# A change to a kernel

A Trainium2 kernel in raw Bass. Each change is traced through the code before it is run; then its result is given, and at the end why.

## The inputs

From the reference program:

~~~python
kernel_name = 'mk_metaformer_d2_conv_nhwc768_r4_4c4161'
~~~

The reference program's inputs, by name, type and shape:

~~~text
x: float32 [8, 16, 16, 192]
L0_conv_qkv_w: float32 [576, 192]
L0_conv_qkv_b: float32 [576]
L0_conv_proj_w: float32 [192, 192]
L0_conv_proj_b: float32 [192]
L0_conv_rel_pos_h: float32 [27, 16]
L0_conv_rel_pos_w: float32 [27, 16]
L0_ffn_in_weight: float32 [768, 192]
L0_ffn_in_bias: float32 [768]
L0_ffn_out_weight: float32 [768, 192]
L1_conv_w1: complex64 [4, 48, 48]
L1_conv_b1: complex64 [4, 48]
L1_conv_w2: complex64 [4, 48, 48]
L1_conv_b2: complex64 [4, 48]
L1_conv_Wb: float32 [192, 192]
L1_conv_bb: float32 [192]
L1_ffn_gate_w: float32 [8, 192]
L1_ffn_w1: float32 [8, 192, 768]
L1_ffn_b1: float32 [8, 768]
L1_ffn_w2: float32 [8, 768, 192]
L1_ffn_b2: float32 [8, 192]
~~~

## The kernel

This version passes the check below. Parts that the changes do not touch are left out, as marked.

~~~python
from contextlib import ExitStack
import concourse.bass as bass
from concourse import mybir
F32 = mybir.dt.float32
BF16 = mybir.dt.bfloat16
I32 = mybir.dt.int32
ALU = mybir.AluOpType
ACT = mybir.ActivationFunctionType
X = mybir.AxisListType.X
ds = bass.ds
P = 128
NIMG = 8
SIDE = 16
TOK = SIDE * SIDE
NTOK = NIMG * TOK
NT = NTOK // P
D = 192
C = 96
# ... lines 19 to 21 left out
HD = 16
# ... lines 23 to 32 left out
HID = 768
HT = HID // P
FREQ = SIDE * (SIDE // 2 + 1)
FT = FREQ // 2
# ... lines 37 to 39 left out
FREE = NE * CAP
GROUPS = NT // 4
DX = D + 4
XB = 4
W1W = HT * P + HT // 2 * P + HT
BIG = -1.0e30
DOWN, UP = 122144, 181376
# ... lines 47 to 55 left out
def metaformer(nc, a, out):
    with ExitStack() as ctx:
# ... lines 58 to 63 left out
        ps = ctx.enter_context(nc.psum_tensor("ps", [P, 8, 512], F32))
# ... lines 65 to 68 left out
        xs_d = dram("xs_d", (FREE + P, DX))
        x = sb("x", [P, NT, D])
        ident = sb("ident", [P, P])
# ... lines 72 to 111 left out
        def memory(offset, end):
            pos = [offset]
            def place(name, shape, dt=F32):
                t = nc.alloc_sbuf_tensor_at(name, shape, dt, offset=pos[0])
                size = 4
                for n in shape[1:]:
                    size *= n
                pos[0] += -(-size // 32) * 32
                assert pos[0] <= end
                return t
            return place
        w1e = sb("w1e", [P, NE, W1W])
        w2e = sb("w2e", [P, NE, HT, D])
        b2e = sb("b2e", [P, NE, D])
        up = memory(UP, 229376)
        ao = up("ao", [C + 1, 2, NTOK])
        wproj = up("wproj", [C + 1, 2, D])
        win = up("win", [P, W1W])
        wout = up("wout", [P, HT, D])
        xt = up("xt", [C + 1, 2, 512])
        wb = up("wb", [C + 1, 2, D])
        dft = up("dft", [P, 2, 2 * FREQ])
        idft = up("idft", [FT, 2, 2, TOK])
        aw1 = up("aw1", [C, 2, 3, C])
        aw2 = up("aw2", [C, 2, 2, 2, C])
        ab1 = up("ab1", [C, 2, 2])
        ab2 = up("ab2", [FT, 4 * C])
        down = memory(DOWN, UP)
        xn = down("xn", [P, 4, D])
        xf = down("xf", [C, 2, 2, 2, FREQ])
        y1 = down("y1", [C, 2, 2, 2, FREQ])
# ... lines 143 to 148 stand in the diff
        rev = down("rev", [P, 4, NE])
        step128 = down("step128", [P, NE, 40])
# ... lines 151 to 157 stand in the diff
        rstd4 = down("rstd4", [P, 4])
        g = {n: down("g_" + n, [P, 4, NE]) for n in
             ("logit", "sub", "exp", "prob", "eq", "one1", "one2", "rest", "both", "tot", "cum", "slot", "t")}
        v4 = {n: down("v_" + n, [P, 4]) for n in ("max", "sum", "rsum", "m1", "k1", "m2", "k2", "den", "rden",
                                                  "w1", "w2", "s1", "s2")}
        v8 = {n: down("e_" + n, [P, NE]) for n in ("next", "cnt", "padded", "end")}
        next_i = down("next_i", [P, NE], I32)
        above = down("above", [P, NE, 40])
        ended = down("ended", [P, 40, NE])
        tile = {n: down("tile_" + n, [P, 40]) for n in ("ended", "begin", "used", "inside", "slot", "expert", "rev")}
# ... lines 168 to 178 stand in the diff
        ys = over_ht("ys", [P, 2, D])
        yb = over_ht("yb", [P, D])
        names = ("spare_ok x_in0 x_in1 x_in2 x_in3 ident_in rel_in w1_in w2_in w3_in "
                 "stat_ok aggr_ok var_ok sd_ok rstd_ok ones_ok zero_ok "
                 "n1 t1 xt1_ok q1_ps k1_ps v1_ps q1_ok k1_ok v1_ok k1_out0 k1_out1 q1_out kp_out "
                 "rel_ps relh_ok relw_ok rel_out0 rel_out1 low_ok k1_low q1_low c_low0 c_low1 "
                 "const_in lb0 lb1 lf0 lf1 v_pair "
                 "m_ps m_red m_turned m_row_ok m_in t_ps t_exp pv o_zero o_tr o_rec o_nrm o_ok o_out o_last0 o_last1 "
# ... lines 187 to 197 stand in the diff
        def keys_stored(eng):
            for k in range(2):
                eng.wait_ge(s[f"k1_out{k}"], 1 + 16 * 4 * (NIMG // 2))
            eng.wait_ge(s["kp_out"], 64)
        def rel_copies(eng, copy, r):
            kind = r % 2
            out_ = rels[:, kind, :].rearrange("p (b t) -> p b t", b=NIMG)
            for j in range(4):
                eng.wait_ge(s["rel_ps"], 4 * r + j + 1)
                bank = ps[0:84, 4 * kind + j, :]
                if kind == 0:
                    rows = bank.rearrange("p (r x) -> p r x", r=4)
                    n = NIMG * WS
                    copy(out_[:, :, 4 * WS * j:4 * WS * (j + 1)].rearrange("p b (r w) -> p r b w", r=4),
                         rows[:, :, 0:n].rearrange("p r (b w) -> p r b w", b=NIMG), "relh_ok")
                    copy(out_[:, :, MAINC + 8 * j:MAINC + 8 * (j + 1)].rearrange("p b (r w) -> p r b w", r=4),
                         rows[:, :, n:P].rearrange("p r (b w) -> p r b w", b=NIMG), "relh_ok")
                else:
                    cols = bank.rearrange("p (r b h) -> p r b h", r=4, b=NIMG)
                    full = out_[:, :, 0:MAINC].rearrange("p b (h w) -> p w b h", w=WS)
                    if j < 3:
                        copy(full[:, 4 * j:4 * j + 4], cols, "relw_ok")
                    else:
                        copy(full[:, 12:14], cols[:, 0:2], "relw_ok")
# ... lines 222 to 229 left out
        def _(sp):
            for name in from_one:
                sp.sem_inc(s[name], 1)
# ... lines 233 to 236 left out
            sp.dma_start(ident[:], a["ident"]).then_inc(s["ident_in"], 16)
# ... lines 238 to 248 left out
            sp.dma_start(xs_d[FREE:, :], a["free_rows"]).then_inc(s["free_in"], 16)
            with sp.Fori(0, NIMG // 2) as it:
                for u in range(2):
                    sp.wait_ge(s["k1_low"], 1 + 2 * it + u + 1)
                    for gq in range(2):
                        sp.dma_start(k_d[0][gq * C:(gq + 1) * C, ds(PAD0 + KBLK * u + it * (2 * KBLK), KBLK)],
                                     kst[:, u, gq, :]).then_inc(s[f"k1_out{u}"], 16)
                        sp.dma_start(k_d[1][gq * C:(gq + 1) * C, ds(PAD0 + KBLK * u + it * (2 * KBLK), KBLK)],
# ... lines 257 to 274 left out
            def load_pair(p, n, low, queries_keys=True, positions=True):
                Q, K = (qb, kb) if low else (qa, ka)
                for e in range(2):
                    r = e * HALF
                    sq = s[("lb" if low else "lf") + str(n)]
                    if queries_keys:
                        sp.dma_start(Q[r:r + HD, n, :], q_d[low][ds(HD * e + 2 * HD * p, HD), :]).then_inc(sq, 16)
                        sp.dma_start(K[r:r + HD, n, :], k_d[low][ds(HD * e + 2 * HD * p, HD), :]).then_inc(sq, 16)
                    if positions:
                        for kind in range(2):
                            sp.dma_start(Q[r + HD + WS * kind:r + HD + WS * (kind + 1), n, :],
                                         rel_d[low][kind][ds(WS * e + 2 * WS * p, WS), :]).then_inc(sq, 16)
# ... lines 287 to 347 left out
            for k in range(2):
                sp.wait_ge(s["o_ok"], 1 + 2 * (NPAIR - 1) + k + 1)
                for par in range(2):
                    for e in range(2):
                        r = HALF * par + 32 * e
                        rows = slice(C - 2 * HD + HD * e, C - HD + HD * e)
                        dst = ao[rows, 1, 4 * TOK * k:4 * TOK * (k + 1)].rearrange("p (q par t) -> p q par t", q=2, par=2)
# ... lines 355 to 359 left out
            for dst, name in ((gate, "gate"), (tri, "tri"), (rev, "rev"), (step128, "step128"),
                              (scan0, "scan0"), (first_slot, "first_slot"), (places, "places")):
# ... lines 362 to 367 left out
            sp.dma_start(out[0:NT].rearrange("t p d -> p t d"), x[:]).then_inc(s["res_out"], 16)
            sp.dma_start(out[NT], a["free_rows"][:, 0:D]).then_inc(s["res_out"], 16)
            sp.wait_ge(s["g_run"], GROUPS + 1)
            for e in range(NE):
                first = sp.value_load(next_i[0:1, e:e + 1], min_val=0, max_val=FREE - P)
                sp.dma_start(xs_d[ds(first, P), :], a["free_rows"]).then_inc(s["free_in"], 16)
            def first_slot_of(j):
                return sp.value_load(tile_slot[0:1, ds(j, 1)], min_val=0, max_val=FREE)
            def load_rows(j, b, first=None):
                if first is None:
                    first = first_slot_of(j)
                sp.dma_start(xs[:, b, :], xs_d[ds(first, P), :]).then_inc(s[f"xs_in{b}"], 16)
            sp.wait_ge(s["g_tab"], 2)
            firsts = [first_slot_of(j) for j in range(XB)]
            sp.wait_ge(s["free_in"], 16 * (NE + 1))
            sp.wait_ge(s["sc"], 16 * 2 * NT)
# ... lines 384 to 386 left out
            with sp.Fori(0, rounds) as it:
                for u in range(XB):
                    sp.wait_ge(s["e_ys"], 1 + XB * it + u + 1)
                    load_rows(XB * it + XB + u, u)
            for j in range(XB * (rounds + 1), NTILE):
                sp.wait_ge(s["e_ys"], 1 + j - XB + 1)
                load_rows(j, j % XB)
        @block.gpsimd
        def _(pool):
# ... lines 396 to 412 left out
            def values(p, nbuf):
                for lo, hi, rows in ((0, 2 * NIMG, 98), (2 * NIMG, 3 * NIMG + 1, P)):
                    nc.gpsimd.tensor_copy(
                        vp[0:rows, nbuf, lo:hi, :, 0:HD],
                        v_all[0:rows, lo:hi, ds(p * 32, 32)].rearrange("p k (e d) -> p k e d", e=2)
# ... lines 418 to 426 left out
                pool.wait_ge(s["ones_ok"], lates[0])
            keys_stored(pool)
            pool.wait_ge(s["q1_out"], 64)
            for k in range(2):
                pool.wait_ge(s[f"rel_out{k}"], 64)
            late_op(nc.gpsimd.memset(ao[C:C + 1, :, :], 1.0))
            late_op(nc.gpsimd.memset(xt[C:C + 1, :, :], 1.0))
            for dst, name in ((wproj, "wproj"), (wb, "wb")):
                nc.gpsimd.dma_start(dst[0:C], a[name][0:C]).then_inc(s["w2_in"], 16)
                nc.gpsimd.dma_start(dst[C:C + 1], a[name][C:C + 1]).then_inc(s["w2_in"], 16)
            for dst, name in ((win, "win"), (wout, "wout"), (dft, "dft"), (idft, "idft"), (ab1, "ab1")):
                nc.gpsimd.dma_start(dst[:], a[name]).then_inc(s["w2_in"], 16)
            nc.gpsimd.dma_start(aw1[:, :, 0:2, :], a["aw1"]).then_inc(s["w2_in"], 16)
            nc.gpsimd.dma_start(aw2[:, :, 0, :, :], a["aw2"]).then_inc(s["w2_in"], 16)
            nc.gpsimd.dma_start(aw2[:, :, 1, 1, :], a["aw2"][:, :, 0, :]).then_inc(s["w2_in"], 16)
            nc.gpsimd.dma_start(ab2[:], a["ab2"].broadcast_to([FT, 4 * C])).then_inc(s["w2_in"], 16)
            pool.wait_ge(s["w2_in"], 16 * 13)
            late_op(nc.gpsimd.tensor_scalar(aw1[:, :, 2, :], aw1[:, :, 1, :], -1.0, None, ALU.mult))
            late_op(nc.gpsimd.tensor_scalar(aw2[:, :, 1, 0, :], aw2[:, :, 0, 1, :], -1.0, None, ALU.mult))
            with pool.Fori(0, NPAIR // 2 - 1) as it:
                for nbuf in range(2):
                    pool.wait_ge(s["pv"], 1 + 10 * it + 5 * nbuf + 5)
                    values(2 * it + 2 + nbuf, nbuf)
            for k in range(2):
# ... lines 451 to 466 stand in the diff
                pool.wait_ge(s["e_ys"], 1 + j + 1)
                if j:
                    pool.wait_ge(s["added"], 16 * j)
                nc.gpsimd.indirect_dma_start(
                    acc, bass.IndirectOffsetOnAxis(ap=place_i[:, j % 2:j % 2 + 1], axis=0), ys[:, j % 2, :], None,
                    compute_op=ALU.add).then_inc(s["added"], 16)
            pool.wait_ge(s["added"], 16 * NTILE)
        @block.scalar
        def _(act):
            def copy(dst, src, done):
                nc.scalar.activation(dst, src, ACT.Copy).then_inc(s[done], 1)
            prepared = [0]
            def prepare(func):
                prepared[0] += 1
                nc.scalar.activation(spare[:, prepared[0]:prepared[0] + 1], spare[:, 0:1], func)
            act.wait_ge(s["spare_ok"], 1)
            prepare(ACT.Sqrt)
            parts = [0]
            def deviation(lo, hi):
                parts[0] += 1
                act.wait_ge(s["var_ok"], parts[0])
                nc.scalar.activation(rstd[:, lo:hi], rstd[:, lo:hi], ACT.Sqrt).then_inc(s["sd_ok"], 1)
            act.wait_ge(s["zero_ok"], 4)
            deviation(0, 4)
# ... lines 491 to 493 left out
            def queries(i, u, first):
                act.wait_ge(s["q1_ps"], i + 1)
                copy(qt[:, :, ds(first, TOK)], ps[0:C, 2, :].rearrange("p (g t) -> p g t", g=2), "q1_ok")
            turned_image(0, 0)
            deviation(4, NT)
            with act.Fori(0, NIMG // 2 - 1) as it:
# ... lines 500 to 530 left out
            with act.Fori(0, NPAIR // 2 - 1) as it:
# ... lines 532 to 543 left out
            def gelus(it):
                for m in range(HT):
                    act.wait_ge(s["h_ps"], it * (HT // 2) + m // 2 + 1)
                    if m == 0:
                        act.wait_ge(s["f_ps"], 1 + it * 2)
                    nc.scalar.activation(ht[:, m, :], ps[:, 2 + m % 4, :], ACT.Gelu,
                                         bias=win[:, W1W - HT + m:W1W - HT + m + 1]).then_inc(s["h_ok"], 1)
            def spectrum(it, chunks=(0, 1)):
                for k in [2 * c + i for c in chunks for i in range(2)]:
                    act.wait_ge(s["a_x"], 1 + it * 4 + k + 1)
                    copy(xf[:, k // 2, k % 2, :, :].rearrange("p r f -> p (r f)"), ps[0:C, 2 + k, 0:2 * FREQ], "a_xf")
            def rectified(it):
                for k in range(4):
                    act.wait_ge(s["a_p1"], it * 4 + k + 1)
                    nc.scalar.activation(y1[:, k // 2, k % 2, :, :].rearrange("p i f -> p (i f)"),
                                         ps[0:C, 2 + k, 0:2 * FREQ], ACT.Relu,
# ... lines 560 to 570 left out
            def mixing(it):
                spectrum(it, (0,))
                root(it - 1)
                act.wait_ge(s["a_out"], 1 + it * 2)
                turned_tokens(it + GROUPS)
# ... lines 576 to 586 left out
            for it in range(GROUPS - 1):
                gelus(it)
                turned_hidden(it + 1)
            gelus(GROUPS - 1)
# ... lines 591 to 594 left out
            turned_tokens(GROUPS)
            spectrum(0)
            rectified(0)
            with act.Fori(1, GROUPS - 1) as it:
                mixing(it)
            mixing(GROUPS - 1)
            root(GROUPS - 1)
            turned_rows(GROUPS - 1)
            prepare(ACT.Exp)
            exponentials(GROUPS - 1)
            prepare(ACT.Gelu)
            def gelu(j, u):
                act.wait_ge(s["e_h"], j + 1)
                for m in range(HT):
                    nc.scalar.activation(hts[:, u, m, :], ps[:, 1 + 2 * u + m % 2, m // 2 * P:(m // 2 + 1) * P],
                                         ACT.Gelu, bias=wst[:, u, W1W - HT + m:W1W - HT + m + 1]).then_inc(s["e_g"], 1)
# ... lines 611 to 616 left out
            with act.Fori(0, (NTILE - 3) // XB) as it:
# ... lines 618 to 624 left out
        def _(dve):
            def stats(t):
                nc.vector.bn_stats(stat[:, ds(t, 1), :], x[:, ds(t, 1), :]).then_inc(s["stat_ok"], 1)
            mvf = mv[:].rearrange("p t k -> p (t k)")
            def normal(dst, t):
                return nc.vector.tensor_scalar(dst, x[:, ds(t, 1), :], mvf[:, ds(t * 2, 1)], rstd[:, ds(t, 1)],
                                               ALU.subtract, ALU.mult)
# ... lines 632 to 661 left out
            def keys_values(i, u, outs, t2):
# ... lines 663 to 669 left out
                nc.vector.tensor_copy(v_all[0:98, ds(t2, 2), :],
                                      ps[0:98, 5, 0:2 * D].rearrange("p (k d) -> p k d", k=2)).then_inc(s["v1_ok"], 1)
                dve.wait_ge(s["v1_ps"], t2 + 2)
                nc.vector.tensor_copy(v_all[:, ds(i + 2 * NIMG, 1), :], ps[:, 6:7, 0:D]).then_inc(s["v1_ok"], 1)
            with dve.Fori(0, NIMG // 2 - 1) as it:
# ... lines 675 to 758 left out
            def carry_wait():
                nc.vector.tensor_copy(carry4[:], ident[0:1, 0:1])
            def onto_residual(t, bank, made, group_tile=None):
                xi = x[:, ds(t, 2), :]
# ... lines 763 to 767 left out
                for k in range(2):
                    if group_tile is None:
                        stats(t + k)
                    else:
                        nc.vector.bn_stats(st4[:, group_tile + k, :], x[:, ds(t + k, 1), :]).then_inc(s["n_stat"], 1)
# ... lines 773 to 791 left out
            with dve.Fori(0, GROUPS - 1) as it:
# ... lines 793 to 797 left out
            dve.wait_ge(s["t4"], 1 + GROUPS)
            normals(0)
            residual("f_ps", NT // 2, GROUPS - 1)
            variances(3, NT - 4, NT, 1e-6)
            inv_std(NT - 4, NT)
            def biases(it):
                for k in range(4):
                    dve.wait_ge(s["a_p2"], it * 4 + k + 1)
                    nc.vector.tensor_tensor(y2[:, k // 2, k % 2, :], ps[0:FT, 2 + k, 0:4 * C], ab2[:], ALU.add
                                            ).then_inc(s["a_y2"], 1)
            tt, red = nc.vector.tensor_tensor, nc.vector.tensor_reduce
            chain = [0]
            def link(group, ins):
                chain[0] += 1
                ins.then_inc(s["gchain"], 1)
                dve.wait_ge(s["gchain"], LINKS * group + chain[0])
            def per8(v):
                return v.unsqueeze(2).broadcast_to([P, 4, NE])
            def flat(v):
                return v[:].rearrange("p t e -> p (t e)")
            def by_expert(v):
                return flat(v).rearrange("p (e t) -> p e t", e=NE)
            def mixed(it):
                for k in range(2):
                    dve.wait_ge(s["a_out"], 1 + it * 2 + k + 1)
                    onto_residual(it * 4 + 2 * k, 6 + k, NT + it * 2 + k, 2 * k)
                dve.wait_ge(s["n_stat"], 4 * it + 4)
                carry_wait()
                for k in range(4):
# ... lines 827 to 843 stand in the diff
                link(group, red(v4["max"][:], g["logit"][:], X, ALU.max))
                link(group, tt(g["sub"][:], g["logit"][:], per8(v4["max"][:]), ALU.subtract))
                dve.wait_ge(s["g_exp"], group + 1)
                link(group, red(v4["sum"][:], g["exp"][:], X, ALU.add))
                link(group, nc.vector.reciprocal(v4["rsum"][:], v4["sum"][:]))
                link(group, tt(g["prob"][:], g["exp"][:], per8(v4["rsum"][:]), ALU.mult))
                def pick(p_, m, k_, one):
                    link(group, red(v4[m][:], g[p_][:], X, ALU.max))
                    link(group, tt(g["eq"][:], g[p_][:], per8(v4[m][:]), ALU.is_equal))
                    link(group, tt(g["t"][:], g["eq"][:], rev[:], ALU.mult))
                    link(group, red(v4[k_][:], g["t"][:], X, ALU.max))
                    link(group, tt(g[one][:], rev[:], per8(v4[k_][:]), ALU.is_equal))
                pick("prob", "m1", "k1", "one1")
                link(group, nc.vector.scalar_tensor_tensor(g["rest"][:], g["one1"][:], -2.0, g["prob"][:],
                                                           ALU.mult, ALU.add))
                pick("rest", "m2", "k2", "one2")
                tt(g["both"][:], g["one1"][:], g["one2"][:], ALU.add).then_inc(s["g_both"], 1)
                link(group, tt(v4["den"][:], v4["m1"][:], v4["m2"][:], ALU.add))
                link(group, nc.vector.tensor_scalar(v4["den"][:], v4["den"][:], 1e-9, None, ALU.add))
# ... lines 863 to 872 stand in the diff
                link(group, nc.vector.tensor_tensor_scan(flat(g["cum"]), scan0[:].rearrange("p e t -> p (e t)"),
                                                         flat(g["tot"]), 0.0, ALU.mult, ALU.add))
                link(group, tt(flat(g["t"]), flat(g["cum"]), flat(g["tot"]), ALU.subtract))
                link(group, tt(g["slot"][:], by_expert(g["t"]).rearrange("p e t -> p t e"),
                               v8["next"][:].unsqueeze(1).broadcast_to([P, 4, NE]), ALU.add))
                link(group, tt(g["slot"][:], g["slot"][:],
                               ps[:, 1, 0:4 * NE].rearrange("p (t e) -> p t e", e=NE), ALU.add))
# ... lines 880 to 886 stand in the diff
                token_rows(it - 1)
                if more:
                    dve.wait_ge(s["a_x"], 1 + it * 4 + 4)
                    normals(it + 1)
                choices(it - 1)
                biases(it)
                slots(it - 1)
                mixed(it)
            dve.wait_ge(s["w2_in"], 16 * 13)
            dve.wait_ge(s["moe_in"], 16 * 7)
            nc.vector.tensor_copy(v8["next"][:], first_slot[:])
            dve.wait_ge(s["a_x"], 1 + 4)
# ... lines 899 to 910 stand in the diff
                ins.then_inc(s["tchain"], 1)
                dve.wait_ge(s["tchain"], steps[0])
            dve.wait_ge(s["g_run"], GROUPS)
            nc.vector.tensor_copy(next_i[:], v8["next"][:]).then_inc(s["g_run"], 1)
            step(tt(v8["cnt"][:], v8["next"][:], first_slot[:], ALU.subtract))
            step(tt(above[:], v8["cnt"][:].unsqueeze(2).broadcast_to([P, NE, 40]), step128[:], ALU.is_gt))
            step(red(v8["padded"][:], above[:], X, ALU.add))
            step(nc.vector.tensor_scalar(v8["padded"][:], v8["padded"][:], float(P), None, ALU.mult))
            step(nc.vector.tensor_tensor_scan(v8["end"][:], ones[:, 0:NE], v8["padded"][:], 0.0, ALU.mult, ALU.add))
            ends = v8["end"][:].unsqueeze(1).broadcast_to([P, 40, NE])
            step(tt(ended[:], ends, step128[:].rearrange("p e j -> p j e"), ALU.is_le))
            step(red(tile["ended"][:], ended[:], X, ALU.add))
            step(nc.vector.tensor_scalar(tile["expert"][:], tile["ended"][:], float(NE - 1), None, ALU.min))
            nc.vector.tensor_copy(texp_i[:], tile["expert"][:]).then_inc(s["g_tab"], 1)
            step(tt(ended[:], ended[:], ends, ALU.mult))
            step(red(tile["begin"][:], ended[:], X, ALU.max))
            step(tt(tile["inside"][:], step128[:, 0, :], tile["begin"][:], ALU.subtract))
            step(nc.vector.tensor_scalar(tile["used"][:], tile["ended"][:], float(NE), None, ALU.is_lt))
            step(tt(tile["inside"][:], tile["inside"][:], tile["used"][:], ALU.mult))
            step(nc.vector.scalar_tensor_tensor(tile["slot"][:], tile["ended"][:], float(CAP), tile["inside"][:],
                                                ALU.mult, ALU.add))
            nc.vector.tensor_copy(tile_slot[:], tile["slot"][:]).then_inc(s["g_tab"], 1)
            step(nc.vector.tensor_scalar(tile["rev"][:], tile["expert"][:], -1.0, float(NE), ALU.mult, ALU.add))
            dve.wait_ge(s["g_tab"], 2)
            dve.wait_ge(s["w3_in"], 16 * (2 * NE + 1))
            def weights(j, u, gelus):
                e = dve.value_load(texp_i[0:1, ds(j, 1)], min_val=0, max_val=NE - 1)
                if gelus is not None:
                    dve.wait_ge(s["e_g"], gelus)
                nc.vector.tensor_copy(wst[:, u, :], w1e[:, ds(e, 1), :].rearrange("p o w -> p (o w)")
                                      ).then_inc(s["e_wc"], 1)
            def result(j, b, u, adds):
                e = dve.value_load(texp_i[0:1, ds(j, 1)], min_val=0, max_val=NE - 1)
                dve.wait_ge(s["e_y"], j + 1)
                nc.vector.tensor_tensor(yb[:], ps[:, 5, 0:D], b2e[:, ds(e, 1), :].rearrange("p o d -> p (o d)"),
# ... lines 946 to 949 left out
                nc.vector.scalar_tensor_tensor(wrow[:, 0:1], xs[:, b, D + 3:D + 4], tile["rev"][:, ds(j, 1)],
                                               xs[:, b, D + 2:D + 3], ALU.is_equal, ALU.mult).then_inc(s["e_wd"], 1)
                dve.wait_ge(s["e_wd"], j + 1)
                tt(wrow[:, 1:2], wrow[:, 0:1], xs[:, b, D + 1:D + 2], ALU.add).then_inc(s["e_w"], 1)
                dve.wait_ge(s["e_w"], j + 1)
                nc.vector.tensor_scalar(ys[:, u, :], yb[:], wrow[:, 1:2], None, ALU.mult).then_inc(s["e_ys"], 1)
            for j in range(2):
                weights(j, j, None)
            for j in range(XB):
                weights(j + 2, j % 2, HT * (j + 1))
                result(j, j, j % 2, j - 1 if j >= 2 else None)
            with dve.Fori(1, NTILE // XB) as it:
                for u in range(XB):
                    weights(XB * it + u + 2, u % 2, HT * (XB * it + u + 1))
                    result(XB * it + u, u, u % 2, XB * it + u - 1)
            for j in range(XB * (NTILE // XB), NTILE):
                if j + 2 < NTILE:
                    weights(j + 2, j % 2, HT * (j + 1))
                result(j, j % XB, j % 2, j - 1)
        @block.tensor
        def _(pe):
# ... lines 971 to 976 left out
            def turn_image(i, u, first=False):
# ... lines 978 to 980 left out
                for k in range(2):
                    for c in range(2):
                        last = nc.tensor.transpose(ps[0:C, u, c * TOK + k * P:c * TOK + (k + 1) * P],
                                                   xn1[:, u, k, c * C:(c + 1) * C], ident[:])
# ... lines 985 to 1006 left out
            with pe.Fori(0, NIMG // 2 - 1) as it:
# ... lines 1008 to 1071 left out
            def max_turn(p, n):
                pe.wait_ge(s["m_red"], 20 * p + 20)
                pe.wait_ge(s["m_row_ok"], 2 * p)
                for q in range(2):
                    nc.tensor.transpose(ps[0:16, MAX_BANKS[2], 98 * q:98 * q + 98], negm[0:98, n, 16 * q:16 * q + 16],
                                        ident[0:98, 0:98])
                nc.tensor.transpose(ps[0:8, MAX_BANKS[2], 2 * P:3 * P], nege[:, n, :], ident[:]).then_inc(s["m_turned"], 1)
# ... lines 1079 to 1172 left out
            def project(i, bank):
                for k in range(2):
                    last = two(ps[:, bank, k * D:(k + 1) * D], lambda c: ao[:, c, ds(i * TOK + k * P, P)],
                               lambda c: wproj[:, c, :])
                last.then_inc(s["p_ps"], 1)
            def turn(src):
                for c in range(2):
                    for k in range(4):
                        last = nc.tensor.transpose(ps[0:C, c, k * P:(k + 1) * P], src[:, k, c * C:(c + 1) * C], ident[:])
# ... lines 1182 to 1187 left out
            for i in range(NIMG):
                if i % 4 == 0:
                    pe.wait_ge(s[f"o_last{i // 4}"], 64)
                if i >= 4:
                    pe.wait_ge(s["res"], 1 + i - 3)
                project(i, 2 + i % 4)
            def tokens_normal(group):
                pe.wait_ge(s["n4"], group * 4 + 4)
            def turn_hidden(src):
                for c in range(2):
                    for k in range(4):
                        last = nc.tensor.transpose(ps[:, c, k * P:(k + 1) * P], src[:, k, 64 * c:64 * c + P], ident[:])
                last.then_inc(s["t4"], 1)
            def hidden_layer(it):
                pe.wait_ge(s["xt4_ok"], it * 2 + 2)
                for i in range(HT // 2):
                    if i == 2:
                        pe.wait_ge(s["h_ok"], it * HT + 2)
                    banks = [2 + (2 * i + q) % 4 for q in range(2)]
                    for q in range(2):
                        m = 2 * i + q
                        mm(ps[:, banks[q], :], win[:, m * P:(m + 1) * P], xh[:, 1 - q, :], start=True, stop=False)
                    for q in range(2):
                        half = (HT + i) * P
# ... lines 1212 to 1222 stand in the diff
            tokens_normal(0)
            turn_hidden(xn)
# ... lines 1225 to 1239 stand in the diff
                    c, i = k // 2, k % 2
                    for q in range(2):
                        last = mm(ps[0:C, 2 + k, 0:2 * FREQ], xn[:, 2 * i + q, c * C:(c + 1) * C], dft[:, q, :],
                                  start=(q == 0), stop=(q == 1))
                    last.then_inc(s["a_x"], 1)
            def mix(k):
                for c in range(2):
                    rows = C + c
                    mm(ps[:, 6 + k // 2, (k % 2) * D:(k % 2 + 1) * D], xt[0:rows, c, k * P:(k + 1) * P],
                       wb[0:rows, c, :], start=(c == 0), stop=False)
            def first_layer(it, c):
                for part in range(2):
                    k = 2 * c + part
                    if part == 0:
                        pe.wait_ge(s["a_xf"], it * 4 + 2 * c + 2)
                    dst = ps[0:C, 2 + k, 0:2 * FREQ]
                    mm(dst, aw1[:, c, part, :], xf[:, c, :, 0, :], start=True, stop=False)
                    mm(dst, aw1[:, c, (2, 0)[part], :], xf[:, c, :, 1, :], start=False, stop=True).then_inc(s["a_p1"], 1)
            def second_layer(it):
                pe.wait_ge(s["xt4_ok"], 2 * GROUPS + it * 2 + 2)
                pe.wait_ge(s["res"], 1 + NT + it * 2)
                for k in (0, 2):
                    mix(k)
                pe.wait_ge(s["a_y1"], it * 4 + 4)
                for k in range(4):
                    i, f = k // 2, k % 2
                    for c in range(2):
                        for r in range(2):
                            last = mm(ps[0:FT, 2 + k, c * 2 * C:(c + 1) * 2 * C], y1[:, c, r, i, f * FT:(f + 1) * FT],
                                      aw2[:, c, r, :, :], start=(r == 0), stop=(r == 1))
                    last.then_inc(s["a_p2"], 1)
            def inverse(it, i):
                for k in (2 * i, 2 * i + 1):
                    q = k % 2
                    if q == 0:
                        pe.wait_ge(s["a_y2"], 1 + it * 4 + 2 * i + 2)
                    else:
                        mix(k)
                    for f in range(2):
                        for r in range(2):
                            last = mm(ps[:, 6 + i, q * D:(q + 1) * D], idft[:, f, r, q * P:(q + 1) * P],
                                      y2[:, i, f, :].rearrange("p (c r d) -> p c r d", c=2, r=2)[:, :, r, :],
# ... lines 1282 to 1292 stand in the diff
                for k in range(4):
                    for c in range(2):
                        last = mm(ps[:, 0, k * NE:(k + 1) * NE], xtm[:, c, k * P:(k + 1) * P], gate[:, c, :],
                                  start=(c == 0), stop=(c == 1))
                last.then_inc(s["g_ps"], 1)
            def ranks(group):
                pe.wait_ge(s["g_both"], group + 1)
                both = g["both"][:].rearrange("p t e -> p (t e)")
                mm(ps[:, 1, 0:4 * NE], tri[:], both, start=True, stop=True).then_inc(s["g_rank"], 1)
                mm(ps[:, 1, 4 * NE:8 * NE], ones[:], both, start=True, stop=True).then_inc(s["g_rank"], 1)
            def mixing(it, more):
                forward(it)
                first_layer(it, 0)
                pe.wait_ge(s["xt4_ok"], 2 * GROUPS + it * 2 + 2)
                turn_rows(it - 1)
                first_layer(it, 1)
                gates(it - 1)
                second_layer(it)
                ranks(it - 1)
                inverse(it, 0)
                if more:
                    tokens_normal(GROUPS + 1 + it)
                    pe.wait_ge(s["g_slot"], 2 * it)
                    turn(xn)
                inverse(it, 1)
            pe.wait_ge(s["h_ok"], GROUPS * HT)
            pe.wait_ge(s["moe_in"], 16 * 7)
            pe.wait_ge(s["xz"], 1)
            forward(0)
            first_layer(0, 0)
            first_layer(0, 1)
            second_layer(0)
            inverse(0, 0)
# ... lines 1326 to 1335 stand in the diff
            pe.wait_ge(s["w3_in"], 16 * (2 * NE + 1))
            def turn_x(j, u, loaded):
                pe.wait_ge(s[f"xs_in{u}"], loaded)
                pe.wait_ge(s["e_xt"], j)
                for c in range(2):
                    last = nc.tensor.transpose(ps[:, 0, c * P:(c + 1) * P], xs[:, u, 64 * c:64 * c + P], ident[:])
                last.then_inc(s["e_t"], 1)
            def first(j, u, gelus):
                pe.wait_ge(s["e_wc"], j + 1)
                pe.wait_ge(s["e_xt"], j + 1)
                if gelus is not None:
                    pe.wait_ge(s["e_g"], gelus)
                def hidden(m):
                    return ps[:, 1 + 2 * u + m % 2, m // 2 * P:(m // 2 + 1) * P]
                for m in range(HT):
                    mm(hidden(m), wst[:, u, m * P:(m + 1) * P], xst[:, 1 - m % 2, :], start=(m < 2), stop=False,
                       skip_group_check=True)
                for m in range(HT):
                    r = slice(64 * (m % 2), 64 * (m % 2) + 64)
                    half = (HT + m // 2) * P
                    last = mm(hidden(m), wst[r, u, half:half + P], xst[r, m % 2, :], start=False, stop=True,
                              skip_group_check=True)
                last.then_inc(s["e_h"], 1)
            def second(j, u):
                e = pe.value_load(texp_i[0:1, ds(j, 1)], min_val=0, max_val=NE - 1)
                pe.wait_ge(s["e_g"], HT * (j + 1))
                pe.wait_ge(s["e_ys"], 1 + j)
                for k in range(HT):
                    last = mm(ps[:, 5, 0:D], hts[:, u, k, :], w2e[:, ds(e, 1), k, :], start=(k == 0), stop=(k == HT - 1))
# ... lines 1365 to 1371 left out
            with pe.Fori(0, (NTILE - 3) // XB) as it:
                for u in range(XB):
                    j = XB * it + u + 2
                    first(j, u % 2, HT * (XB * it + u + 1))
                    turn_x(XB * it + u + 3, (u + 3) % XB, it * 16 + 16 * (1 + (u + 3) // XB))
                    second(XB * it + u + 1, (u + 1) % 2)
            first(NTILE - 1, (NTILE - 1) % 2, HT * (NTILE - 2))
            second(NTILE - 2, (NTILE - 2) % 2)
            second(NTILE - 1, (NTILE - 1) % 2)
def constants():
# ... lines 1382 to 1409 left out
    spec = np.fft.rfftn(eye, axes=(1, 2), norm="ortho").reshape(TOK, FREQ)
    dft = np.concatenate([spec.real, spec.imag], 1)[order].astype(np.float32)
    fe = np.eye(FREQ).reshape(FREQ, SIDE, SIDE // 2 + 1)
    inv = [np.fft.irfftn(fe * z, s=(SIDE, SIDE), axes=(1, 2), norm="ortho").reshape(FREQ, TOK)[:, order]
# ... lines 1414 to 1418 left out
    free_rows = np.zeros((P, DX), np.float32)
    free_rows[:, D] = NTOK + np.arange(P)
    return {
        "ident": np.eye(P, dtype=np.float32),
        "kconst": kconst, "qconst": qconst,
        "dft": dft.reshape(2, P, 2 * FREQ).transpose(1, 0, 2),
# ... lines 1425 to 1430 left out
        "places": np.arange(NTOK, dtype=np.float32).reshape(NT, P).T,
# ... lines 1432 to 1445 left out
def packed(w, b):
    import numpy as np
    cols = w.reshape(D, HT, P)
    full = [cols[64:, m] if m % 2 == 0 else cols[:P, m] for m in range(HT)]
    half = [np.concatenate([cols[:64, m], cols[P:, m + 1]]) for m in range(0, HT, 2)]
    return np.concatenate(full + half + [b.reshape(HT, P).T], 1)
# ... lines 1452 to 1458 left out
def layout(v):
# ... lines 1460 to 1469 left out
    arr["wout"] = v["L0_ffn_out_weight"].reshape(HT, P, D).transpose(1, 0, 2)
# ... lines 1471 to 1473 left out
    w1, w2 = parts(np.ascontiguousarray(v["L1_conv_w1"])), parts(np.ascontiguousarray(v["L1_conv_w2"]))
    arr["aw1"], arr["aw2"] = (
        np.stack([np.stack([diagonal(w[2 * c:2 * c + 2, :, :, r]) for r in range(2)], 1) for c in range(2)], 1)
        for w in (w1, w2))
# ... lines 1478 to 1482 left out
    arr["w2e"] = v["L1_ffn_w2"].reshape(NE, HT, P, D).transpose(2, 0, 1, 3)
# ... lines 1484 to 1499 left out
~~~

## The check

Each version is built for the chip and then run in the instruction-level simulator with its race detector on. The run must end, and the outputs must be finite and agree with the reference within bounds. A version can fail by a data race, a semaphore race, a deadlock, NaN or inf, wrong values, a read of memory that it has not written, or a refusal by the build. The simulator fills memory that was never written with NaN and refuses most reads of bytes that still belong to an earlier tile.

## Change 1, to the kernel above

~~~diff
--- before.py
+++ after.py
@@ -143,6 +143,9 @@
         y2 = down("y2", [FT, 2, 2, 4 * C])
         ht = down("ht", [P, HT, 512])
         xh = down("xh", [P, 2, 512])
+        xh_at = DOWN + 4 * (4 * D + 2 * 4 * 2 * FREQ + 16 * C + HT * 512)
+        over_xh = memory(xh_at, xh_at + 4 * 2 * 512)
+        ht_end = memory(xh_at - 2 * 4 * 4 * DX, xh_at)
         gate = down("gate", [C, 2, NE])
         tri = down("tri", [P, P])
         ones = down("ones", [P, P])
@@ -151,7 +154,7 @@
         scan0 = down("scan0", [P, NE, 4])
         first_slot = down("first_slot", [P, NE])
         places = down("places", [P, NT])
-        slot_i = [down(f"slot_i{k}", [P, 2, 4], I32) for k in range(2)]
+        slot_i = [down(f"slot_i{k}", [P, 2, 4], I32) for k in range(GROUPS)]
         place_i = down("place_i", [P, 2], I32)
         st4 = down("st4", [P, 4, 6])
         mv4 = down("mv4", [P, 4, 2])
@@ -168,11 +171,12 @@
         tile_slot = down("tile_slot_i", [P, 40], I32)
         texp_i = down("texp_i", [P, 40], I32)
         wrow = down("wrow", [P, 2])
-        rows = [down(f"rows{k}", [P, 4, DX]) for k in range(2)]
+        rows3 = down("rows3", [P, 4, DX])
         carry4 = down("carry4", [1, 1])
         xtm = down("xtm", [C, 2, 512])
         xst = down("xst", [P, 2, P])
-        over_ht = memory(DOWN + 4 * 4 * D, DOWN + 4 * (4 * D + 2 * 4 * 2 * FREQ + 2 * 4 * 2 * FREQ + 16 * C + HT * 512))
+        rows = [over_xh("rows0", [P, 4, DX])] + [ht_end(f"rows{k}", [P, 4, DX]) for k in (1, 2)] + [rows3]
+        over_ht = memory(DOWN + 4 * 4 * D, xh_at - 2 * 4 * 4 * DX)
         xs = over_ht("xs", [P, XB, DX])
         wst = over_ht("wst", [P, 2, W1W])
         hts = over_ht("hts", [P, 2, HT, P])
@@ -187,11 +191,11 @@
                  "ao_in p_ps res n4 t4 xt4_ok h_ps h_ok f_ps "
                  "a_x a_xf a_p1 a_y1 a_p2 a_y2 a_out moe_in xz "
                  "n_stat n_aggr n_var n_sd n_inv g_n g_t g_xt g_ps gchain g_exp g_both g_col g_rank g_run g_slot g_tab sc "
-                 "scattered tchain free_in res_out "
+                 "tchain free_in res_out "
                  "xs_in0 xs_in1 xs_in2 xs_in3 e_t e_xt e_wc e_h e_g e_y e_yb e_place e_wd e_w e_ys added")
         s = {n: sem(n) for n in names.split()}
         from_one = ("xt1_ok q1_ok k1_ok k1_low v1_ok t1 k1_out0 k1_out1 o_ok t_exp pv o_out res t4 f_ps "
-                    "a_x a_y2 a_out scattered e_ys").split()
+                    "a_x a_y2 a_out e_ys").split()
         block = ctx.enter_context(nc.Block())
         def rel_done(eng, r):
             eng.wait_ge(s[("relh_ok", "relw_ok")[r % 2]], (8, 5)[r % 2] * (r // 2 + 1))
@@ -451,16 +455,13 @@
                 pool.wait_ge(s[f"o_last{k}"], 64)
             nc.gpsimd.memset(ones[:], 1.0).then_inc(s["xz"], 1)
             for group in range(GROUPS):
-                last = group == GROUPS - 1
                 pool.wait_ge(s["g_slot"], 2 * group + 2)
                 pool.wait_ge(s["g_col"], 4 * group + 4)
                 for t in range(4):
                     for k in range(2):
                         nc.gpsimd.indirect_dma_start(
-                            xs_d[:, :], bass.IndirectOffsetOnAxis(ap=slot_i[last][:, k, t:t + 1], axis=0),
-                            rows[last][:, t, :], None).then_inc(s["sc"], 16)
-                pool.wait_ge(s["sc"], 128 * (group + 1))
-                pool.sem_inc(s["scattered"], 1)
+                            xs_d[:, :], bass.IndirectOffsetOnAxis(ap=slot_i[group][:, k, t:t + 1], axis=0),
+                            rows[group][:, t, :], None).then_inc(s["sc"], 16)
             pool.wait_ge(s["res_out"], 32)
             acc = out.rearrange("t p d -> (t p) d")
             for j in range(NTILE):
@@ -827,17 +828,15 @@
                     nc.vector.bn_aggr(mv4[:, k, :], st4[:, k, :]).then_inc(s["n_aggr"], 1)
                 dve.wait_ge(s["n_aggr"], 4 * it + 4)
                 nc.vector.tensor_scalar(rstd4[:], mv4[:, :, 1], 1e-5, None, ALU.add).then_inc(s["n_var"], 1)
-            def token_rows(group, last=False):
+            def token_rows(group):
                 dve.wait_ge(s["n_sd"], group + 1)
                 nc.vector.reciprocal(rstd4[:], rstd4[:]).then_inc(s["n_inv"], 1)
-                if not last:
-                    dve.wait_ge(s["scattered"], 1 + group)
                 dve.wait_ge(s["n_inv"], group + 1)
                 for k in range(4):
-                    nc.vector.tensor_scalar(rows[last][:, k:k + 1, 0:D], x[:, ds(group * 4 + k, 1), :], mv4[:, k, 0:1],
+                    nc.vector.tensor_scalar(rows[group][:, k:k + 1, 0:D], x[:, ds(group * 4 + k, 1), :], mv4[:, k, 0:1],
                                             rstd4[:, k:k + 1], ALU.subtract, ALU.mult).then_inc(s["g_n"], 1)
-                nc.vector.tensor_copy(rows[last][:, :, D], places[:, ds(group * 4, 4)]).then_inc(s["g_col"], 1)
-            def choices(group, last=False):
+                nc.vector.tensor_copy(rows[group][:, :, D], places[:, ds(group * 4, 4)]).then_inc(s["g_col"], 1)
+            def choices(group):
                 chain[0] = 0
                 dve.wait_ge(s["g_ps"], group + 1)
                 link(group, nc.vector.tensor_copy(flat(g["logit"]), ps[:, 0, 0:4 * NE]))
@@ -863,10 +862,10 @@
                 link(group, nc.vector.reciprocal(v4["rden"][:], v4["den"][:]))
                 link(group, tt(v4["w1"][:], v4["m1"][:], v4["rden"][:], ALU.mult))
                 link(group, tt(v4["w2"][:], v4["m2"][:], v4["rden"][:], ALU.mult))
-                nc.vector.tensor_copy(rows[last][:, :, D + 1], v4["w2"][:]).then_inc(s["g_col"], 1)
-                tt(rows[last][:, :, D + 2], v4["w1"][:], v4["w2"][:], ALU.subtract).then_inc(s["g_col"], 1)
-                nc.vector.tensor_copy(rows[last][:, :, D + 3], v4["k1"][:]).then_inc(s["g_col"], 1)
-            def slots(group, last=False):
+                nc.vector.tensor_copy(rows[group][:, :, D + 1], v4["w2"][:]).then_inc(s["g_col"], 1)
+                tt(rows[group][:, :, D + 2], v4["w1"][:], v4["w2"][:], ALU.subtract).then_inc(s["g_col"], 1)
+                nc.vector.tensor_copy(rows[group][:, :, D + 3], v4["k1"][:]).then_inc(s["g_col"], 1)
+            def slots(group):
                 dve.wait_ge(s["g_rank"], 2 * group + 2)
                 link(group, nc.vector.tensor_copy(by_expert(g["tot"]),
                                                   ps[:, 1, 4 * NE:8 * NE].rearrange("p (t e) -> p e t", e=NE)))
@@ -880,7 +879,7 @@
                 for k, one in enumerate(("one1", "one2")):
                     link(group, tt(g["t"][:], g["slot"][:], g[one][:], ALU.mult))
                     link(group, red(v4[f"s{k + 1}"][:], g["t"][:], X, ALU.add))
-                    nc.vector.tensor_copy(slot_i[last][:, k, :], v4[f"s{k + 1}"][:]).then_inc(s["g_slot"], 1)
+                    nc.vector.tensor_copy(slot_i[group][:, k, :], v4[f"s{k + 1}"][:]).then_inc(s["g_slot"], 1)
                 tt(v8["next"][:], v8["next"][:], by_expert(g["cum"])[:, :, 3], ALU.add).then_inc(s["g_run"], 1)
                 assert chain[0] == LINKS
             def mixing(it, more):
@@ -899,12 +898,12 @@
             normals(1)
             biases(0)
             mixed(0)
-            with dve.Fori(1, GROUPS - 1) as it:
+            for it in range(1, GROUPS - 1):
                 mixing(it, True)
             mixing(GROUPS - 1, False)
-            token_rows(GROUPS - 1, True)
-            choices(GROUPS - 1, True)
-            slots(GROUPS - 1, True)
+            token_rows(GROUPS - 1)
+            choices(GROUPS - 1)
+            slots(GROUPS - 1)
             steps = [0]
             def step(ins):
                 steps[0] += 1
@@ -1212,11 +1211,12 @@
                         r = slice(64 * q, 64 * q + 64)
                         last = mm(ps[:, banks[q], :], win[r, half:half + P], xh[r, q, :], start=False, stop=True)
                     last.then_inc(s["h_ps"], 1)
-                pe.wait_ge(s["h_ok"], it * HT + HT)
                 pe.wait_ge(s["res"], 1 + NT // 2 + it * 2)
-            def output_layer(half):
+            def output_layer(it, half):
                 for k in (2 * half, 2 * half + 1):
                     for m in range(HT):
+                        if k == 0:
+                            pe.wait_ge(s["h_ok"], it * HT + m + 1)
                         last = mm(ps[:, 6 + half, (k % 2) * D:(k % 2 + 1) * D], ht[:, m, k * P:(k + 1) * P],
                                   wout[:, m, :], start=(m == 0), stop=(m == HT - 1))
                 last.then_inc(s["f_ps"], 1)
@@ -1225,15 +1225,15 @@
             pe.wait_ge(s["res"], 1 + NT // 2)
             for it in range(GROUPS - 1):
                 hidden_layer(it)
-                output_layer(0)
+                output_layer(it, 0)
                 tokens_normal(it + 1)
                 turn_hidden(xn)
-                output_layer(1)
+                output_layer(it, 1)
             hidden_layer(GROUPS - 1)
-            output_layer(0)
+            output_layer(GROUPS - 1, 0)
             tokens_normal(GROUPS)
             turn(xn)
-            output_layer(1)
+            output_layer(GROUPS - 1, 1)
             def forward(it):
                 pe.wait_ge(s["a_y2"], 1 + it * 4)
                 for k in range(4):
@@ -1282,11 +1282,11 @@
                                       start=False, stop=(f == 1 and r == 1))
                     if q == 1:
                         last.then_inc(s["a_out"], 1)
-            def turn_rows(group, own=False):
+            def turn_rows(group):
                 pe.wait_ge(s["g_n"], 4 * group + 4)
                 for c in range(2):
                     for k in range(4):
-                        last = nc.tensor.transpose(ps[0:C, c, k * P:(k + 1) * P], rows[own][:, k, c * C:(c + 1) * C], ident[:])
+                        last = nc.tensor.transpose(ps[0:C, c, k * P:(k + 1) * P], rows[group][:, k, c * C:(c + 1) * C], ident[:])
                 last.then_inc(s["g_t"], 1)
             def gates(group):
                 pe.wait_ge(s["g_xt"], 2 * group + 2)
@@ -1326,10 +1326,10 @@
             tokens_normal(GROUPS + 1)
             turn(xn)
             inverse(0, 1)
-            with pe.Fori(1, GROUPS - 1) as it:
+            for it in range(1, GROUPS - 1):
                 mixing(it, True)
             mixing(GROUPS - 1, False)
-            turn_rows(GROUPS - 1, True)
+            turn_rows(GROUPS - 1)
             gates(GROUPS - 1)
             ranks(GROUPS - 1)
             pe.wait_ge(s["g_tab"], 1)
~~~

### Trace

1. The diff in order.
 - Layout: adds `xh_at`, `over_xh` and `ht_end`.
 - `slot_i` grows from 2 to GROUPS (4) tiles.
 - `rows` becomes four tiles: rows0 over `xh`, rows1 and rows2 over the end of `ht`, rows3 in `down`. `over_ht` gets a lower end.
 - Semaphore `scattered` goes from the names and from `from_one`.
 - Pool: indexes `rows[group]` and `slot_i[group]`, and drops the per-group `sc` wait and `sem_inc`.
 - DVE: `token_rows`, `choices` and `slots` index by group; the `scattered` wait goes; `Fori(1, 3)` becomes a Python loop.
 - PE: the `h_ok` wait moves from the end of `hidden_layer` into `output_layer` (banks 6 and 7); `turn_rows` indexes by group (banks 0 and 1); its loop is unrolled.

2. Addresses. From DOWN: xn 3072, xf 4608, y1 4608, y2 6144, ht 12288, which sums to 30720. `xh_at` is DOWN + 4*(768 + 2304 + 1536 + 3072) = DOWN + 30720, exactly where `xh` begins. One rows tile is 4*196*4 = 3136 bytes, a multiple of 32. rows0 fits in xh's 4096. `ht_end` starts at DOWN+24448; rows1 ends at 27584 and rows2 at 30720, which equals the asserted end, and the assert is `<=`.

3. Does `over_ht` still fit below 24448? It starts at 3072. xs is 3136, wst 2*1158*4 = 9264 rounded to 9280, hts 6144, ys 1536, yb 768. The sum is 20864, so the end is 23936. That leaves 512 bytes, and no expert buffer touches rows1 or rows2. `down` gains 64 bytes of `slot_i` and loses one 3136-byte tile, so it shrinks.

4. Can rows0 be written while `xh` is still read? The readers are the matmuls of `hidden_layer`, the last one for it=3. The first write of rows0 is `token_rows(0)`, inside DVE `mixing(1)`. Before it DVE ran `residual("f_ps", NT // 2, GROUPS - 1)` on the output of PE's later `output_layer(3, ...)`, and then `dve.wait_ge(s["a_x"], 1 + 4)`, which `forward(0)` raises after it. The Trainium skill's TensorE page says matmuls start and complete in program order, so the xh reads are finished.

5. The same question for rows1 and rows2 over ht slices m=2..5. Their last reader is `output_layer(GROUPS - 1, 1)`, ahead of `forward(0)` on PE. Their first writes are in `token_rows(1)` and `token_rows(2)`, later than step 4's wait. ACT's Gelu writes come before those reads through `h_ok`. Ordered.

6. The moved `h_ok` wait. For it=0, k=0, PE waits for 1, 2, ..., 6, each just before it reads `ht[:, m, ...]`. k=1 follows on PE after 6 was seen; k=2 and 3 run in half 1, later still. For it=3 the values are 19..24. Each ht slice is therefore written before it is read.

7. Did the old early wait guard any bank? The next `hidden_layer` writes banks 2..5, which ACT reads through `ps[:, 2 + m % 4, :]`. Before it starts, k=0 has waited for it*6+6, so all six reads are finished. Within a layer, i=2 reuses banks 2 and 3 after `it * HT + 2`. The output goes to banks 6 and 7, which ACT's gelus do not read, and the `res` wait that frees them remains. ACT overwrites ht in gelus(it+1) only after `f_ps` reaches 1+2*(it+1), that is after both halves of it. No cycle: gelu m needs only `h_ps` and the earlier `f_ps`, and every `h_ps` increment of this layer is issued before the new waits.

8. What did `scattered` protect? DVE waited so that `rows[0]` and `slot_i[0]` were not overwritten under a scatter. Now groups 0, 1, 2 and 3 write rows0..rows3 and slot_i0..3 once each. Pool reads `rows[group]` after `g_slot` >= 2*group+2 and `g_col` >= 4*group+4; group 0 gives 2 and 4, group 3 gives 8 and 16. Each group raises g_col once in token_rows and three times in choices, and g_slot twice in slots. The `g_n` writes of columns 0..191 precede these on the DVE queue, which the skill calls strict FIFO. Columns 192..195 come from the four g_col writes, so all 196 columns are filled.

9. The `sc` total: 4 groups * 8 DMAs * 16 = 512, and SP waits for `16 * 2 * NT` = 512, the full count. No partial value is waited on in the printed lines, so overlapping DMAs cannot satisfy a wait early. `free_in` and `added` are untouched.

10. Do more scatters in flight collide in `xs_d`? Slots come from `v8["next"]` plus rank, and `next` advances after each group by the group's counts, so groups write disjoint rows. SP's free rows start at the final `next`, past every used slot. The last group's scatters were already unordered with those writes before the change, so this disjointness carries the argument in both versions. SP loads from xs_d after sc 512.

11. PE's `turn_rows` without the scatter delay. mixing(1) reads rows0 after g_n 4; mixing(2) reads rows1 after 8; mixing(3) reads rows2 after 12; the final call reads rows3 after 16. Could it write bank 1 under DVE's rank reads? g_n for group 3 is raised after `slots(2)` in DVE order. In loop trips `turn(xn)` waits `g_slot` 2*it, which the previous slots(it-1) completes. Both banks are free.

12. Python loops: `it` = 1, 2 covers the old Fori range, and index 3 is called separately. Integer arguments already pass through mixed(0) and mixing(3). ACT keeps its Fori and has matching counts, since every wait is by value. `chain[0]` is reset in choices and the assert for LINKS sees the same links. The local names `rows` in `mix`, `values` and the SP block do not shadow the list in the users shown.

13. g["both"] and the other shared choice tiles: did they lean on the removed wait? `slots` waits `g_rank` 2*group+2 before the next group's choices, so PE has finished reading both. rstd4 and mv4 never went through Pool. The omitted ACT lines (turned_hidden, turned_rows) are not judged; the diff leaves them as they were.

14. The riskiest new access is `rows[0]` written over `xh`. It is closed by `dve.wait_ge(s["a_x"], 1 + 4)` and the f_ps residual before it; rows1 and rows2 close the same way. The finer h_ok waits give each slice its own count. No fault emerges, so the forecast is that the version passes, with a small remainder for the omitted lines.

Verdict before the run: it passes the check (chance of passing: 90 in 100).

### Result

The version passed the check. It also gave the right result on a Trainium2 chip.

## Why change 1 passed

A near version read memory that it had not written, or went out of bounds:

~~~text
RuntimeError: Attempt to read data for sbuf tensor e_next_109 (id: 105) accessed memory that's potentially conflicting with
  - rows0_130 (line 115, 
~~~

From that version to this one:

~~~diff
--- before.py
+++ after.py
@@ -144,5 +144,5 @@
         ht = down("ht", [P, HT, 512])
         xh = down("xh", [P, 2, 512])
-        xh_at = DOWN + 4 * (4 * D + 2 * 4 * 2 * FREQ + 2 * 4 * 2 * FREQ + 16 * C + HT * 512)
+        xh_at = DOWN + 4 * (4 * D + 2 * 4 * 2 * FREQ + 16 * C + HT * 512)
         over_xh = memory(xh_at, xh_at + 4 * 2 * 512)
         ht_end = memory(xh_at - 2 * 4 * 4 * DX, xh_at)
~~~

The easiest thing to break is the placement. `rows0` carries its own address, and `place` asserts only against the end it is given.

In this version `xh_at` adds 768 + 2304 + 1536 + 3072 elements, so it is DOWN + 30720 bytes. That is where `down` puts `xh`, after `xn`, `xf`, `y1`, `y2` and `ht`. `2*4*2*FREQ` is 2304 elements, which already covers `xf` and `y1` together (1152 each).

The near version counts that term twice. `xh_at` moves 9216 bytes up to DOWN + 39936, while `xh` ends at DOWN + 34816. `rows0` then lies over live `down` tiles. The message names `e_next`, which is `v8["next"]`, read by DVE, as conflicting with `rows0`. The asserts do not fire because their bounds move with `xh_at`.

At the right address the reuse is safe in time. The `xh` and `ht` matmuls precede `forward(0)` on PE, and DVE passes `dve.wait_ge(s["a_x"], 1 + 4)` before `token_rows(0)`. The Trainium skill's TensorE page says matmuls complete in program order. Each group then has its own `rows` and `slot_i`, written once, so the removed `scattered` wait has nothing left to guard.

The placement rule comes from the code and the message.

The trace in hindsight. The forecast was right. Step 2 decided it: its sum of 30720 bytes is exactly what the near version gets wrong. Steps 4 and 5 close the reuse in time. Recounted: `over_ht` ends at 23936 below 24448, `sc` reaches 512, and `rows1` starts in `ht` slice 2. Step 14 names the time order of `rows[0]` over `xh` as riskiest, whereas the near run shows the address was. Step 10 rests on left-out lines: "past every used slot" ignores that a 128-row write at the end of one expert's rows could enter the next expert's, which depends on `CAP`. The results show no harm from it in the runs made. Step 13 leaves the omitted ACT lines unjudged, and the pass covers them.

To carry over. When a tile is placed by a hand-written offset over an earlier one, add up the sizes of all tiles before it and match the sum to the offset, since a bound derived from the same offset cannot catch the error. Then find the wait that puts the old tile's last read before the new tile's first write.
